# A change to a kernel

A Trainium2 kernel in raw Bass. Each change is traced through the code before it is run; then its result is given, and at the end why.

## The inputs

The reference program's inputs, by name, type and shape:

~~~text
x: float32 [32, 128, 128]
ctx_1024: float32 [32, 77, 128]
g_xattn: float32 [1]
g_ffn: float32 [1]
L0_xattn_w_q: float32 [128, 128]
L0_xattn_w_k: float32 [128, 128]
L0_xattn_w_v: float32 [128, 128]
L0_xattn_w_o: float32 [128, 128]
L0_ffn_sW1: float32 [1, 128, 512]
L0_ffn_sb1: float32 [1, 512]
L0_ffn_sW2: float32 [1, 512, 128]
L0_ffn_sb2: float32 [1, 128]
L0_ffn_rW1: float32 [15, 128, 256]
L0_ffn_rb1: float32 [15, 256]
L0_ffn_rW2: float32 [15, 256, 128]
L0_ffn_rb2: float32 [15, 128]
L0_ffn_gW: float32 [128, 15]
L0_ffn_gb: float32 [15]
~~~

## The kernel

This version passes the check below. Parts that the changes do not touch are left out, as marked.

~~~python
import math
from contextlib import ExitStack
import concourse.bass as bass
from concourse import mybir
P = 128
F32 = mybir.dt.float32
F32R = mybir.dt.float32r
I32 = mybir.dt.int32
U32 = mybir.dt.uint32
ALU = mybir.AluOpType
ACT = mybir.ActivationFunctionType
AX = mybir.AxisListType
EPS = 1e-5
def flamingo_kernel(nc, x, ctxT, g_xattn, g_ffn, wqT, wkT, wvT, woT, w1_chunks, b1_cols, sW2, w2_experts, b2, sb2,
                    gW, gb, ident, picks, consts, out):
    B, S, D = x.shape
    KP = ctxT.shape[1] // B
    KV = KP - 1
    H, DK = 16, 8
# ... lines 20 to 25 left out
    GB = 4
    NG = B // GB
    GT = GB * S
    GK = GB * KP
    EP = gW.shape[1]
    E = EP - 1
    NCH = w1_chunks.shape[1]
    CR, CS = 2, 4
    K = 3
    SCALE = float(DK) ** -0.5
    HALF = NG // 2
    BT = HALF * GT
    BLK = 256
    BC = BLK // P
    NX = NY = 4
    NF = BT * K // BLK
    NT = E + 1
    NB = NF + NT // 2
    NU = 2 * NB
    NW = NT // 2
    SLOTS = NF + NT
    PAIRED = NX - 1
# ... lines 48 to 70 stand in the diff
        return n * (2 * 16 if r == PAIRED else 16)
    def wholes(u):
        return u + 1 - (u + 1) // NX
    with ExitStack() as ctx:
        def sb(name, shape, dt=F32):
            return ctx.enter_context(nc.sbuf_tensor(name, shape, dt))
        def sem(name):
            return ctx.enter_context(nc.semaphore(name))
        x_all = sb("x_all", [P, B, D])
        xn2_all = sb("xn2_all", [P, B, D])
        w2_all = sb("w2_all", [P, E * CR * P])
# ... lines 82 to 87 left out
        w1 = sb("w1", [P, 2, NCH, P], F32R)
# ... lines 89 to 92 left out
        gw_sb = sb("gw_sb", [P, EP])
        gb_bc = sb("gb_bc", [P, E])
        con = sb("con", [P, consts.shape[1]])
        after = con[:, 0:P]
        expert_rows = con[0:EP, P:2 * P]
# ... lines 98 to 111 stand in the diff
        ident_r = sb("ident_r", [P, P], F32R)
        half_pow = sb("half_pow", [P, GB])
# ... lines 114 to 116 left out
        zeros = sb("zeros", [P, 4 * D])
# ... lines 118 to 126 left out
        pair_w1 = sb("pair_w1", [P, 2, CR, P])
# ... lines 128 to 130 left out
        oT = sb("oT", [P, 2, 2 * S])
# ... lines 132 to 134 left out
        x2T = sb("x2T", [P, GT])
# ... lines 136 to 142 left out
        picked = sb("picked", [P, GB, K, E])
        chosen = sb("chosen", [P, 2, GB + 1, EP], F32R)
        seen = sb("seen", [P, 2, EP], F32R)
        placed = sb("placed", [P, GB, K, E])
# ... lines 147 to 161 stand in the diff
        s_hi, s_lo = ([k_flat[:, 2 * m * GT + r * GT:2 * m * GT + (r + 1) * GT] for r in range(2)] for m in range(2))
        picks_raw = xn2_all[KS:KT, 0:10, :].rearrange("p t d -> p (t d)")[:, 0:HQ * GK]
        picks_r = w1_ring[KS:KT].rearrange("p r m c f -> p (r m c f)")[:, 0:HQ * GK]
        w1_now = [w1_ring[:, r] for r in range(PAIRED)]
# ... lines 166 to 168 left out
        x_rows = [raw_flat[:, r * BLK:(r + 1) * BLK].rearrange("p (c d) -> p c d", c=BC) for r in range(NX)]
# ... lines 170 to 172 left out
        y_rows = [y_flat[:, r * BLK:(r + 1) * BLK].rearrange("p (c d) -> p c d", c=BC) for r in range(NY)]
# ... lines 174 to 176 left out
        GBACK = GB * K * D
        back_k = k_flat[:, 4 * GT:4 * GT + 5 * GBACK].bitcast(F32)
        back_q = q_stack[:].bitcast(F32).rearrange("p u g t -> p (u g t)")
        back = [b.rearrange("p (m d) -> p m d", m=GB * K) for b in [v_flat[:, r * GBACK:(r + 1) * GBACK] for r in range(2)]
# ... lines 181 to 183 left out
        psum = ctx.enter_context(nc.psum_tensor("psum", [P, 8, 512], F32))
# ... lines 185 to 203 left out
        rows_in = [sem(f"rows{r}_in") for r in range(NX)]
        w2_in = sem("w2_in")
        pair_w1_in = sem("pair_w1_in")
        rows_out = [sem(f"rows{r}_out") for r in range(NY)]
        back_in = [sem(f"back{j}_in") for j in range(NG - 1)]
        last_in = [sem(f"last{b}_in") for b in range(GB)]
        pads_in = [sem(f"pads{h}_in") for h in range(2)]
        spare_in = sem("spare_in")
# ... lines 212 to 217 left out
        pads_ready = sem("pads_ready")
# ... lines 219 to 254 left out
        t1_done = sem("t1_done")
# ... lines 256 to 278 left out
        counted = sem("counted")
        counts_out = sem("counts_out")
        expanded = sem("expanded")
        back_step = sem("back_step")
        filled_step = sem("filled_step")
# ... lines 284 to 293 stand in the diff
        xs_lo_ready = sem("xs_lo_ready")
        l1_done = sem("l1_done")
# ... lines 296 to 323 left out
        def _(sp):
# ... lines 325 to 369 left out
            def load_w1(p):
# ... lines 371 to 373 left out
                sp.dma_start(w_raw[:, p % 2, 0:ends - p * 4, :], w1_chunks[:, p * 4:ends, :]).then_inc(w_raw_in[p % 2], 16)
            pad_words = {}
            def pad_rows(h, e):
                if e % 2 == 0:
                    pad_words[h, e // 2] = sp.value_load(pad_pair[0:1, h * EP // 2 + e // 2:h * EP // 2 + e // 2 + 1], min_val=0, max_val=(1 << 24) - 1)
# ... lines 379 to 405 stand in the diff
                    sp.wait_ge(q_done, NG)
                    sp.wait_ge(v_done, NG)
                    sp.wait_ge(k_sent, NG * 16)
                part = slice(i * E * CR * P // 3, (i + 1) * E * CR * P // 3)
                sp.dma_start(w2_all[:, part], w2_experts[:, part]).then_inc(w2_in, 16)
# ... lines 411 to 451 left out
            for dst, src in ((gb_bc[:], gb.rearrange("(a e) -> a e", a=1).partition_broadcast(P)),
                             (sb2_bc[:], sb2.partition_broadcast(P)), (gw_sb[:], gW), (con[:], consts), (b1c[:], b1_cols),
                             (w2_shared[:], sW2.rearrange("(c p) d -> p c d", p=P))):
                sp.dma_start(dst, src).then_inc(moe_in, 16)
# ... lines 456 to 464 stand in the diff
                    sp.wait_ge(s_done, t * HG)
                if (t - 2) % 3 == 0 and 2 <= (t - 2) // 3 + 1 < PIECES:
# ... lines 467 to 473 left out
                    load_ctx(g + 3)
                if o == 2 and g + 2 < NG:
# ... lines 476 to 483 stand in the diff
                    sp.wait_ge(pads_ready, 1)
                    for e in range(EP // 2) if t == 27 else range(EP // 2, E):
# ... lines 486 to 513 stand in the diff
                sp.wait_ge(combined, (j + 1) * K)
                sp.dma_start(out[j * GB:(j + 1) * GB, :, :].rearrange("b t d -> t b d"), x_all[:, j * GB:(j + 1) * GB, :]).then_inc(out_done, 16)
            for b in range(GB):
                sp.wait_ge(combined, (NG - 1) * K + (b + 1) * K)
                sp.dma_start(out[B - GB + b, :, :], x_all[:, B - GB + b, :]).then_inc(out_done, 16)
            sp.wait_ge(out_done, (NG - 1 + GB) * 16)
        @block.gpsimd
        def _(pool):
            pool.memset(half_pow[:], -0.5)
            pool.memset(pad_count[:], 0.0)
            pool.memset(zeros[:], 0.0).then_inc(zeroed, 1)
# ... lines 525 to 542 left out
            def scatter(r, first, end):
                half = r // HALF
# ... lines 545 to 592 left out
            def gather(n):
                j, m = divmod(n, GB * K)
                half = j // HALF
                if n == 0:
# ... lines 597 to 610 stand in the diff
            while given < len(later):
# ... lines 612 to 627 left out
        def _(act):
# ... lines 629 to 747 left out
            def lead_rows(u):
                act.wait_ge(turned, u + 1)
                if u >= 2:
                    act.wait_ge(l1_done, (u - 1) * CR)
                nc.scalar.activation(xs_hi[u % 2], psum[:, u % 2, 0:BLK], ACT.Copy).then_inc(xs_hi_ready, 1)
            experts_of = {}
# ... lines 754 to 767 stand in the diff
                for c in range(CR):
                    act.wait_ge(l1_done, u * CR + c + 1)
                    for i, e in enumerate(of):
# ... lines 771 to 788 stand in the diff
            nc.scalar.activation(gelu_probe[:], tanh_g[:], ACT.Gelu)
            for u in range(NU):
                gelu(u)
                if u == 0:
                    onT_leaves(B - 1)
                if 4 <= u < 6:
# ... lines 795 to 809 stand in the diff
                    act.wait_ge(s_l1, (j - 1) * CS)
                nc.scalar.activation(s_hi[j % 2], psum[:, j % 2, :], ACT.Copy).then_inc(s_hi_ready, 1)
            def gelu_shared(j):
                if j >= 2:
                    act.wait_ge(s_l2, j - 1)
                elif j == 0:
                    act.wait_ge(y_ready, NU)
# ... lines 817 to 823 stand in the diff
            lead_shared(0)
# ... lines 825 to 832 left out
        def _(dve):
# ... lines 834 to 911 left out
            def indices(r):
# ... lines 913 to 917 left out
                at = (r - NG + 2) * GB
# ... lines 919 to 931 left out
            def rows(r):
# ... lines 933 to 948 left out
            def gates_of(first, end, exps):
# ... lines 950 to 954 left out
                dve.wait_ge(gate_step, first * 3 + 2)
                nc.vector.scalar_tensor_tensor(gate_of[:, first * GB:end * GB, :], exps[:, :, E:E + K], tanh_g[:, 1:2],
                                               inverse[:, 0:n].unsqueeze(2).broadcast_to([P, n, K]), ALU.mult, ALU.mult).then_inc(gate_step, 1)
            def table(h, step):
                ps = table_ps
                if step == 0:
                    dve.wait_ge(counted, h + 1)
                    nc.vector.tensor_tensor(pad_count[:, 0:E], ps[0:1, 16:16 + E], expert_base[0:1, :], ALU.subtract).then_inc(pads_counted, 1)
                    dve.wait_ge(pads_counted, h + 1)
                    by_pair = pad_count[:].rearrange("a (w k) -> a w k", k=2)
                    nc.vector.scalar_tensor_tensor(pad_pair[:, h * EP // 2:(h + 1) * EP // 2], by_pair[:, :, 1], float(AREA), by_pair[:, :, 0], ALU.mult, ALU.add
                                                   ).then_inc(pads_ready, 1)
                    nc.vector.tensor_copy(counts[:], ps[0:EP, 0:2]).then_inc(counts_out, 1)
                elif step == 1:
# ... lines 969 to 999 stand in the diff
                    dve.wait_ge(l1_done, (u - 1) * CR)
                    nc.vector.tensor_copy(xs_whole, psum[:, u % 2, 0:BLK]).then_inc(xs_lo_ready, 1)
                    return
# ... lines 1003 to 1027 stand in the diff
                    ins = nc.vector.tensor_tensor(y_rows[u % NY][:, i * size:(i + 1) * size, :], got[:, i * size:(i + 1) * size, :],
                                                  b2_all[:, bass.ds(e * D, D)].unsqueeze(1).broadcast_to([P, size, P]), ALU.add)
                ins.then_inc(y_ready, 1)
            heads = v_pad[:].rearrange("p u (s c) -> p u s c", c=VP)
            def ones(u):
                dve.wait_ge(v_zeroed, 2 * u + 1)
                nc.vector.memset(heads[:, u, :, 2 * DK:2 * DK + 1], 1.0)
                nc.vector.memset(heads[:, u, :, VP // 2 + DK + 1:VP // 2 + DK + 2], 1.0).then_inc(v_zeroed, 1)
                dve.wait_ge(v_zeroed, 2 * u + 2)
# ... lines 1037 to 1056 left out
            for t in range(B):
# ... lines 1058 to 1109 left out
                if t == 3:
                    dve.wait_ge(moe_in, MOE_IN)
                    dve.wait_ge(zeroed, 2)
                    nc.vector.tensor_copy(after_r[:], after)
# ... lines 1114 to 1138 stand in the diff
                dve.wait_ge(sb2_scaled, 1)
                group = x_all[:, j * GB:(j + 1) * GB, :]
                nc.vector.tensor_tensor(group, group, sb2_bc[:].unsqueeze(1).broadcast_to([P, GB, D]), ALU.add).then_inc(base_added, 1)
            def combine_last(b):
                j, t = NG - 1, B - GB + b
                dve.wait_ge(last_in[b], K * 16)
# ... lines 1145 to 1147 left out
                for k in range(K):
                    if k >= 1:
                        dve.wait_ge(combined, j * K + b * K + k)
                    nc.vector.scalar_tensor_tensor(x_all[:, t, :], back[j][:, k * GB + b, :], gate_of[:, t, k:k + 1], x_all[:, t, :],
                                                   ALU.mult, ALU.add).then_inc(combined, 1)
# ... lines 1153 to 1172 left out
            for u in range(NU):
# ... lines 1174 to 1199 left out
                if u == 13:
                    place(NG - 1)
                    rows(NG - 1)
                if u == 14:
# ... lines 1204 to 1215 stand in the diff
            def add_shared(j):
                dve.wait_ge(s_l2, j + 1)
# ... lines 1218 to 1220 left out
                nc.vector.tensor_tensor(mixed, psum[:, 4 + j % 2 * 2, :].rearrange("p (b d) -> p b d", b=GB), xn2_all[:, group, :], ALU.add).then_inc(s_mixed, 1)
# ... lines 1222 to 1224 left out
                nc.vector.scalar_tensor_tensor(x_all[:, group, :], mixed, tanh_g[:, 1:2], x_all[:, group, :], ALU.mult, ALU.add).then_inc(s_added, 1)
# ... lines 1226 to 1239 left out
        def _(pe):
# ... lines 1241 to 1359 left out
            def ranks(r):
# ... lines 1361 to 1363 left out
                of = chosen[:, r % 2, 0:GB].rearrange("p b e -> p (b e)")
                ps = rank_ps(r)
# ... lines 1366 to 1371 left out
            def table(h, step):
                ps = table_ps
                if step == 0:
                    pe.wait_ge(route_step, (HALF * (h + 1) - 1) * ROUTE + 8)
                    nc.tensor.matmul(ps[0:2, 16:16 + EP], ones_r[:, 0:2], seen[:, h, :], start=True, stop=True)
                    nc.tensor.matmul(ps[0:EP, 0:2], seen[:, h, :], ones_r[:, 0:2], start=True, stop=True).then_inc(counted, 1)
                elif step == 1:
                    pe.wait_ge(counts_out, h + 1)
# ... lines 1380 to 1403 stand in the diff
            pe.wait_ge(ident_in, 16)
# ... lines 1405 to 1422 left out
            def layer1(u):
# ... lines 1424 to 1426 left out
                else:
                    pe.wait_ge(staged, wholes(u))
                for c in range(CR):
                    if u >= 1:
                        pe.wait_ge(gelu_done, (u - 1) * CR + c + 1)
                    ps = psum[:, 2 + c, 0:BLK]
                    if paired(u):
                        for i in range(2):
                            ins = nc.tensor.matmul(ps[:, i * P:(i + 1) * P], pair_w1[:, i, c, :], xs_whole[:, i * P:(i + 1) * P], start=True, stop=True)
                        ins.then_inc(l1_done, 1)
                        continue
                    nc.tensor.matmul(ps, w1_now[u % NX][:, 0, c, :], xs_hi[u % 2], start=True, stop=False)
                    nc.tensor.matmul(ps, w1_now[u % NX][:, 0, c, :], xs_lo[u % 2], start=False, stop=False)
# ... lines 1440 to 1461 stand in the diff
                g, o = divmod(t, GB)
                ahead = g + 2 < NG
                if t + 1 < B:
# ... lines 1465 to 1546 left out
            def layer1_shared(j):
                pe.wait_ge(s_lo_ready, j + 1)
                for c in range(CS):
# ... lines 1550 to 1553 left out
                    ps = psum[:, (2, 3, 5, 7)[c], :]
# ... lines 1555 to 1579 left out
def kernel(**inputs):
# ... lines 1581 to 1583 left out
    data = {k.replace("L0_xattn_", "").replace("L0_ffn_", ""): np.asarray(v) for k, v in inputs.items()}
# ... lines 1585 to 1590 left out
    experts = data["gW"].shape[1]
# ... lines 1592 to 1597 left out
    rows = np.arange(P)
# ... lines 1599 to 1601 left out
    half = data["x"].shape[0] * data["x"].shape[1] // 2
    size = 256
    per = half // size
    whole, units = half * 3 // size, experts + 1
    real = rows < experts * per
    after = rows[:, None] < rows[None]
    expert_rows = (rows[:, None] == rows[None] // per) & real[None] & (rows[:, None] < experts)
    area = 4096
# ... lines 1610 to 1624 stand in the diff
        a = np.ascontiguousarray(data[name])
        arrays[f"in_{name}"] = a
        args.append(nc.dram_tensor(f"in_{name}", a.shape, mybir.dt.from_np(a.dtype), kind="ExternalInput").ap())
    shape = data["x"].shape
# ... lines 1629 to 1632 left out
~~~

## The check

Each version is built for the chip and then run in the instruction-level simulator with its race detector on. The run must end, and the outputs must be finite and agree with the reference within bounds. A version can fail by a data race, a semaphore race, a deadlock, NaN or inf, wrong values, a read of memory that it has not written, or a refusal by the build. The simulator fills memory that was never written with NaN and refuses most reads of bytes that still belong to an earlier tile.

## Change 1, to the kernel above

~~~diff
--- before.py
+++ after.py
@@ -48,23 +48,20 @@
     assert NF == (NX - 1) * NW and NB % NX == 0
     AREA = 4096
     SPARE = (E - 1) * AREA + BT + 2 * BLK
-    LEAST = BT * K // P
-    UNITS = LEAST + NT
     HALF_ROWS = (E + 1) * AREA
-    OUT_CODES = 128
-    UNIT_CODES = HALF_ROWS // P
-    WHOLE_BOUND = "whole blocks are counted in pairs of units"
-    OUT_BOUND = "results are stored to UNITS and their spares, which OUT_CODES exceeds"
-    assert UNITS + E // 2 * BC + NT <= OUT_CODES
+    EXPERT_BOUND = "a slot holds one of the experts"
+    WORD_BOUND = "codes are at most 8 bits each, three to a word"
+    PAIR_BOUND = "codes of units are at most 9 bits each, two to a word"
     VP = 64
     ROUTE = 8
-    TABLE = 7
+    BACK = 14
+    TABLE = 6
     PIECES = -(-NCH // 4)
     TABLE_AT = HALF * GB + 9
     xd = [nc.dram_tensor(f"rows_by_expert{h}", [HALF_ROWS, D], F32) for h in range(2)]
     qd = nc.dram_tensor("q_split", [2, P, 2, GT], F32)
     kd = nc.dram_tensor("k_split", [2, P, 2, GK], F32)
-    yd = [nc.dram_tensor(f"outs_by_unit{h}", [(OUT_CODES + 1) * P, D], F32) for h in range(2)]
+    yd = [nc.dram_tensor(f"outs_by_block{h}", [NB * BLK, D], F32) for h in range(2)]
     def paired(u):
         return u % NX == PAIRED
     def rounds(r, n):
@@ -98,14 +95,15 @@
         at = 2 * P
         expert_iota = con[:, at:at + E]
         expert_base = con[:, at + E:at + 2 * E]
-        before = con[:, at + 2 * E:at + 3 * E]
-        at += 3 * E
+        at += 2 * E
+        before_rows, through_rows, own_rows, before_units = (con[:, at + i * E:at + (i + 1) * E] for i in range(4))
+        at += 4 * E
         floors = con[:, at:at + 2]
-        pair_vals, unit_vals, expert_vals, one_col = (con[:, at + 2 + i:at + 3 + i] for i in range(4))
-        at += 6
+        pair_vals, unit_vals, expert_vals, odd_unit = ([con[:, at + 2 + i:at + 3 + i] for i in n] for n in (range(3), range(3, 5), range(5, 10), range(10, 11)))
+        at += 13
         slot_iota = con[:, at:at + SLOTS]
         unit_iota = con[:, at + SLOTS:at + SLOTS + NT]
-        spare_outs = con[0:1, at + SLOTS + NT:at + 2 * SLOTS + NT]
+        spare_words = con[0:1, at + SLOTS + NT:at + SLOTS + NT + 3]
         after_r = sb("after_r", [P, P], F32R)
         ones_r = sb("ones_r", [P, P], F32R)
         ident_sb = sb("ident_sb", [P, P])
@@ -147,15 +145,16 @@
         row_of = sb("row_of", [P, NG, GB * K], I32)
         gate_of = sb("gate_of", [P, B, K])
         counts = sb("counts", [EP, 2])
-        filled = sb("filled", [P, 4])
-        slot_of = sb("slot_of", [P, 4])
-        block_at = sb("block_at", [P, SLOTS + NT])
-        block_free = sb("block_free", [1, SLOTS])
-        block_table = sb("block_table", [1, 2 * NW, 3, NX + 1], I32)
+        filled = sb("filled", [P, 3])
+        slot_of = sb("slot_of", [P, 3])
+        block_at = sb("block_at", [P, SLOTS])
+        unit_at = sb("unit_at", [P, NT])
+        block_words = sb("block_words", [1, 2 * NW, 3], I32)
         pad_count = sb("pad_count", [1, EP])
         pad_pair = sb("pad_pair", [1, EP], I32)
-        moved = sb("moved", [P, 2, E])
-        where = x2T[:, 0:GB * HALF // 2 * K * E].rearrange("p (t k e) -> p t k e", k=K, e=E)
+        moved = sb("moved", [P, 2, 3, E])
+        where, past = (m.rearrange("p (t k e) -> p t k e", k=K, e=E) for m in (x2T[:, 0:GB * HALF // 2 * K * E],
+                                                                              oT[:].rearrange("p u t -> p (u t)")[:, 0:GB * HALF // 2 * K * E]))
         move = placed[:].rearrange("p b k e -> p (b k e)")[:, 0:GB * HALF // 2 * K].rearrange("p (t k) -> p t k", k=K)
         back_row = sb("back_row", [P, NG, GB * K], I32)
         k_flat = k_heads[:].rearrange("p u g h b k -> p (u g h b k)")
@@ -284,10 +283,10 @@
         filled_out = sem("filled_out")
         slotted = sem("slotted")
         slot_out = sem("slot_out")
+        unit_found = sem("unit_found")
         at_ready = sem("at_ready")
         table_done = sem("table_done")
         table_ready = sem("table_ready")
-        code_step = sem("code_step")
         staged = sem("staged")
         turned = sem("turned")
         xs_hi_ready = sem("xs_hi_ready")
@@ -379,27 +378,35 @@
                 word = pad_words[h, e // 2]
                 count = word % AREA if e % 2 == 0 else word // AREA
                 sp.dma_start(xd[h][bass.ds(count + e * AREA, P), :], zeros[:, 0:D]).then_inc(pads_in[h], 16)
-            codes = {}
+            words, unit_pairs, experts = {}, {}, {}
             def load_rows(u):
                 half, v = divmod(u, NB)
                 if v == 0:
                     sp.wait_ge(table_ready, TABLE * (half + 1))
                     sp.wait_ge(scattered[half], HALF * GB * K * 16)
                     sp.wait_ge(pads_in[half], E * 16)
-                    sp.wait_ge(spare_in, 4 * 16)
+                    sp.wait_ge(spare_in, 2 * 16)
                 if u == 0:
                     sp.wait_ge(w1_ready, PIECES)
                 if v % NX == 0:
-                    _, codes[u // NX] = nc.values_load_multi_w_load_instructions(block_table[0:1, u // NX, 0:2, :], engines=[mybir.EngineType.SP],
-                                                                                 min_val=0, max_val=UNIT_CODES - 1)
+                    _, (words[u // NX], pairs, experts[u // NX]) = nc.values_load_multi_w_load_instructions(
+                        block_words[0:1, u // NX, :], engines=[mybir.EngineType.SP], min_val=0, max_val=(1 << 24) - 1, skip_runtime_bounds_check_because=WORD_BOUND)
+                    unit_pairs[u // NX] = nc.s_assert_within(pairs, 0, (1 << 18) - 1, skip_runtime_bounds_check_because=PAIR_BOUND)
                 if u >= NX:
                     sp.wait_ge(turned, u - NX + 1)
                 if not paired(u):
-                    code = nc.s_assert_within(codes[u // NX][v % NX], 0, UNIT_CODES // 2 - 1, skip_runtime_bounds_check_because=WHOLE_BOUND)
+                    word = words[u // NX]
+                    code = word % 256 if v % NX == 0 else word // (1 << 8) % 256 if v % NX == 1 else word // (1 << 16)
                     sp.dma_start(x_rows[u % NX], xd[half][bass.ds(code * BLK, BLK), :].rearrange("(p c) d -> p c d", c=BC)).then_inc(rows_in[u % NX], 16)
                     return
+                for code, i in ((unit_pairs[u // NX] % 512, 0), (unit_pairs[u // NX] // 512, 1)):
+                    sp.dma_start(x_rows[PAIRED][:, i, :], xd[half][bass.ds(code * P, P), :]).then_inc(rows_in[PAIRED], 16)
+            def load_pair_w1(q):
+                if q >= 1:
+                    sp.wait_ge(l1_done, q * NX * CR)
                 for i in range(2):
-                    sp.dma_start(x_rows[PAIRED][:, i, :], xd[half][bass.ds(codes[u // NX][PAIRED + i] * P, P), :]).then_inc(rows_in[PAIRED], 16)
+                    e = nc.s_assert_within(experts[q] // (1 << 4 * (PAIRED + i)) % 16, 0, E - 1, skip_runtime_bounds_check_because=EXPERT_BOUND)
+                    sp.dma_start(pair_w1[:, i], w1_chunks[:, bass.ds(e * CR + CS, CR), :]).then_inc(pair_w1_in, 16)
             def load_w2(i):
                 if i == 0:
                     sp.wait_ge(xT_done, NG)
@@ -456,9 +463,6 @@
             for h in range(2):
                 sp.dma_start(xd[h][SPARE:SPARE + BLK, :].rearrange("(p c) d -> p (c d)", c=BC), zeros[:, 0:BC * D]
                              ).then_inc(spare_in, 16)
-            def clear_outs(h):
-                sp.dma_start(yd[h][LEAST * P:UNITS * P, :].rearrange("(p c) d -> p c d", p=P), zeros[:, 0:D].unsqueeze(1).broadcast_to([P, NT, D])
-                             ).then_inc(spare_in, 16)
             for t in range(B):
                 g, o = divmod(t, GB)
                 if t >= 1:
@@ -476,8 +480,6 @@
                     send_q(g + 2)
                 if o == 3 and g + 2 < NG:
                     send_k(g + 2)
-                if t == 8 or t == 12:
-                    clear_outs(t // 4 - 2)
                 if 25 <= t < 28:
                     load_w2(t - 25)
                 if t == 27 or t == 29:
@@ -486,28 +488,28 @@
                         pad_rows(0, e)
             for u in range(NX):
                 load_rows(u)
+            load_pair_w1(0)
             sp.wait_ge(av_done, B - 1)
             sp.dma_start(b2_all, b2.partition_broadcast(P)).then_inc(b2_in, 16)
-            def out_at(u, i=0):
-                return nc.s_assert_within(codes[u // NX][NX + 1 + u % NX + i], 0, OUT_CODES - 1, skip_runtime_bounds_check_because=OUT_BOUND) * P
             def store_rows(u):
-                half = u // NB
+                half, v = divmod(u, NB)
                 sp.wait_ge(y_ready, u + 1)
-                if not paired(u):
-                    sp.dma_start(yd[half][bass.ds(out_at(u), BLK), :].rearrange("(p c) d -> p c d", c=BC), y_rows[u % NY]).then_inc(rows_out[u % NY], 16)
-                    return
-                for i in range(2):
-                    sp.dma_start(yd[half][bass.ds(out_at(u, i), P), :], y_rows[PAIRED][:, i, :]).then_inc(rows_out[PAIRED], 16)
+                at = (NF + v // NX if paired(u) else v - v // NX) * BLK
+                dst = yd[half][at:at + BLK, :].rearrange("(c p) d -> p c d" if paired(u) else "(p c) d -> p c d", c=BC)
+                sp.dma_start(dst, y_rows[u % NY]).then_inc(rows_out[u % NY], 16)
             for u in range(NX, NU):
                 if u == NX:
                     load_rows(u)
                     load_rows(u + 1)
                 if u + 2 < NU:
                     load_rows(u + 2)
+                if u % NX == 2:
+                    load_pair_w1(u // NX)
                 store_rows(u - NY)
-                if 20 <= u < 30:
+                if 18 <= u < 30:
                     sp.wait_ge(pads_ready, 2)
-                    pad_rows(1, u - 20)
+                    for e in range((u - 18) * E // 12, (u - 17) * E // 12):
+                        pad_rows(1, e)
             for u in range(NU - NY, NU):
                 store_rows(u)
             for j in range(NG - 1):
@@ -597,14 +599,14 @@
                     pool.wait_ge(st_done, B * HG)
                     pool.wait_ge(av_done, B)
                 if n % (HALF * GB * K) == 0:
-                    pool.wait_ge(back_step, half * 8 + 8)
+                    pool.wait_ge(back_step, (half + 1) * BACK)
                     for q in range(NY):
-                        pool.wait_ge(rows_out[q], rounds(q, NW * (half + 1)))
+                        pool.wait_ge(rows_out[q], 16 * NW * (half + 1))
                 if j < NG - 1:
                     k, b = divmod(m, GB)
                 else:
                     b, k = divmod(m, K)
-                nc.gpsimd.indirect_dma_start(back[j][:, k * GB + b, :], None, yd[half][0:UNITS * P, :],
+                nc.gpsimd.indirect_dma_start(back[j][:, k * GB + b, :], None, yd[half][:, :],
                                              bass.IndirectOffsetOnAxis(ap=back_row[:, j, b * K + k:b * K + k + 1], axis=0)).then_inc(back_in[j] if j < NG - 1 else last_in[b], 16)
             later = [(NG - 3, m) for m in range(1, GB * K)] + [(r, m) for r in (NG - 2, NG - 1) for m in range(GB * K)]
             given = u = 0
@@ -754,14 +756,13 @@
             def read_experts(q):
                 if q % NW == 0:
                     act.wait_ge(table_ready, TABLE * (q // NW + 1))
-                _, experts_of[q] = nc.values_load_multi_w_load_instructions(block_table[0:1, q, 2, :], engines=[mybir.EngineType.Activation],
-                                                                            min_val=0, max_val=E - 1)
-            def load_pair_w1(q):
-                for i in range(2):
-                    act.dma_start(pair_w1[:, i], w1_chunks[:, bass.ds(experts_of[q][PAIRED + i] * CR + CS, CR), :]).then_inc(pair_w1_in, 16)
+                _, (experts_of[q],) = nc.values_load_multi_w_load_instructions(block_words[0:1, q, 2:3], engines=[mybir.EngineType.Activation],
+                                                                               min_val=0, max_val=(1 << 20) - 1, skip_runtime_bounds_check_because=EXPERT_BOUND)
+            def expert(u, i=0):
+                return nc.s_assert_within(experts_of[u // NX] // (1 << 4 * (u % NX + i)) % 16, 0, E - 1, skip_runtime_bounds_check_because=EXPERT_BOUND)
             def gelu(u):
                 half, v = divmod(u, NB)
-                of = experts_of[u // NX][v % NX:v % NX + 2 if paired(u) else v % NX + 1]
+                of = [expert(u, i) for i in range(2 if paired(u) else 1)]
                 size = BLK // len(of)
                 if u >= 2:
                     act.wait_ge(l2_done, u - 1)
@@ -771,18 +772,10 @@
                         ins = nc.scalar.activation(hid[u % 2][:, c, i * size:(i + 1) * size], psum[:, 2 + c, i * size:(i + 1) * size], ACT.Gelu,
                                                    bias=b1c[:, bass.ds(e * CR + (CS + c), 1)])
                     ins.then_inc(gelu_done, 1)
-            pad_words = {}
-            def pad_rows(h, e):
-                if e % 2 == 0:
-                    pad_words[h, e // 2] = act.value_load(pad_pair[0:1, h * EP // 2 + e // 2:h * EP // 2 + e // 2 + 1], min_val=0, max_val=(1 << 24) - 1)
-                word = pad_words[h, e // 2]
-                count = word % AREA if e % 2 == 0 else word // AREA
-                act.dma_start(xd[h][bass.ds(count + e * AREA, P), :], zeros[:, 0:D]).then_inc(pads_in[h], 16)
             x2T_leaves(NG - 2)
             lead_rows(0)
             lead_rows(1)
             read_experts(0)
-            load_pair_w1(0)
             onT_leaves(B - 2)
             oT_leaves(B - 1)
             act.wait_ge(tanh_done, 1)
@@ -795,15 +788,10 @@
                     apply2(NG - 1, (u - 4) * 2, (u - 3) * 2)
                 if u == 7:
                     x2T_leaves(NG - 1)
-                if u == 18:
-                    act.wait_ge(pads_ready, 2)
-                if u in (18, 20, 22, 24, 26):
-                    pad_rows(1, 10 + (u - 18) // 2)
                 if u + 2 < NU and not paired(u + 2):
                     lead_rows(u + 2)
-                if paired(u) and u + 1 < NU:
+                if u % NX == 1 and u + NX < NU:
                     read_experts(u // NX + 1)
-                    load_pair_w1(u // NX + 1)
             def lead_shared(j):
                 act.wait_ge(s_turned, j + 1)
                 if j >= 2:
@@ -817,7 +805,7 @@
                 else:
                     act.wait_ge(l2_done, NU)
                     for r in range(NY):
-                        act.wait_ge(rows_out[r], rounds(r, 2 * NW))
+                        act.wait_ge(rows_out[r], 16 * 2 * NW)
                 for c in range(CS):
                     act.wait_ge(s_l1, j * CS + c + 1)
                     nc.scalar.activation(hid_s[j % 2][:, c, :], psum[:, (2, 3, 5, 7)[c], :], ACT.Gelu, bias=b1c[:, c:c + 1]).then_inc(s_gelu, 1)
@@ -969,31 +957,24 @@
                     dve.wait_ge(expanded, h + 1)
                     nc.vector.tensor_tensor(filled[:, 0:2], ps[:, 2:4], floors, ALU.is_gt).then_inc(filled_step, 1)
                     dve.wait_ge(filled_step, h + 1)
-                    nc.vector.tensor_tensor(filled[:, 2:3], filled[:, 1:2], filled[:, 0:1], ALU.subtract)
-                    nc.vector.tensor_tensor(filled[:, 3:4], filled[:, 1:2], filled[:, 0:1], ALU.add).then_inc(filled_out, 1)
+                    nc.vector.tensor_tensor(filled[:, 2:3], filled[:, 1:2], filled[:, 0:1], ALU.subtract).then_inc(filled_out, 1)
                 elif step == 2:
                     dve.wait_ge(slotted, h + 1)
-                    nc.vector.scalar_tensor_tensor(moved[:, h, :], ps[:, 16:16 + E], float(P), expert_base, ALU.mult, ALU.subtract).then_inc(table_ready, 1)
-                    nc.vector.tensor_copy(slot_of[:], ps[:, 4:8]).then_inc(slot_out, 1)
+                    nc.vector.tensor_copy(slot_of[:], ps[:, 4:7]).then_inc(slot_out, 1)
+                    to_whole, past_whole, first_past = (moved[:, h, i, :] for i in range(3))
+                    nc.vector.tensor_tensor(to_whole, ps[:, 64:64 + E], expert_base, ALU.subtract).then_inc(table_ready, 1)
+                    nc.vector.tensor_scalar(past_whole, ps[:, 80:80 + E], float(NF * BLK + (NT - 1) * P), None, ALU.add).then_inc(table_ready, 1)
+                    nc.vector.tensor_tensor(first_past, ps[:, 96:96 + E], expert_base, ALU.add).then_inc(table_ready, 1)
                     dve.wait_ge(slot_out, h + 1)
-                    nc.vector.tensor_scalar(block_at[:, 0:SLOTS], slot_iota, slot_of[:, 0:1], filled[:, 0:1], ALU.is_equal, ALU.mult)
-                    nc.vector.tensor_scalar(block_at[:, SLOTS:SLOTS + NT], unit_iota, slot_of[:, 2:3], filled[:, 2:3], ALU.is_equal, ALU.mult).then_inc(at_ready, 1)
+                    nc.vector.tensor_scalar(unit_at[:], unit_iota, slot_of[:, 2:3], filled[:, 2:3], ALU.is_equal, ALU.mult).then_inc(unit_found, 1)
+                    nc.vector.tensor_scalar(block_at[:], slot_iota, slot_of[:, 0:1], filled[:, 0:1], ALU.is_equal, ALU.mult).then_inc(unit_found, 1)
+                    dve.wait_ge(unit_found, 2 * h + 2)
+                    nc.vector.tensor_tensor(unit_at[:], unit_at[:], block_at[:, NF:SLOTS], ALU.add).then_inc(at_ready, 1)
                 else:
                     dve.wait_ge(table_done, h + 1)
-                    code, expert, unit = (ps[0:1, i * SLOTS:(i + 1) * SLOTS] for i in range(3))
-                    def of_wholes(line):
-                        return line[:, 0:NF].rearrange("a (w k) -> a w k", k=PAIRED)
-                    def of_units(line):
-                        return line[:, NF:SLOTS].rearrange("a (w k) -> a w k", k=2)
-                    rows_at, outs_at, expert_at = (block_table[:, h * NW:(h + 1) * NW, i] for i in range(3))
-                    nc.vector.scalar_tensor_tensor(block_free[:], code, 0.0, spare_outs, ALU.is_equal, ALU.mult).then_inc(code_step, 1)
-                    nc.vector.tensor_scalar(rows_at[:, :, 0:PAIRED], of_wholes(code), float(SPARE // BLK), None, ALU.add).then_inc(table_ready, 1)
-                    nc.vector.tensor_scalar(rows_at[:, :, PAIRED:NX + 1], of_units(code), float(SPARE // P), None, ALU.add).then_inc(table_ready, 1)
-                    nc.vector.tensor_scalar(expert_at[:, :, 0:PAIRED], of_wholes(expert), float(E - 1), None, ALU.add).then_inc(table_ready, 1)
-                    nc.vector.tensor_scalar(expert_at[:, :, PAIRED:NX + 1], of_units(expert), float(E - 1), None, ALU.add).then_inc(table_ready, 1)
-                    dve.wait_ge(code_step, h + 1)
-                    nc.vector.tensor_tensor(outs_at[:, :, 0:PAIRED], of_wholes(unit), of_wholes(block_free[:]), ALU.add).then_inc(table_ready, 1)
-                    nc.vector.tensor_tensor(outs_at[:, :, PAIRED:NX + 1], of_units(unit), of_units(block_free[:]), ALU.add).then_inc(table_ready, 1)
+                    for i in range(3):
+                        nc.vector.tensor_scalar(block_words[:, h * NW:(h + 1) * NW, i], ps[0:1, i * NW:(i + 1) * NW], spare_words[:, i:i + 1], None, ALU.add
+                                                ).then_inc(table_ready, 1)
             def trail_rows(u):
                 if paired(u):
                     dve.wait_ge(turned, u + 1)
@@ -1003,25 +984,27 @@
                 dve.wait_ge(xs_hi_ready, wholes(u))
                 nc.vector.tensor_tensor(xs_lo[u % 2], psum[:, u % 2, 0:BLK], xs_hi[u % 2].bitcast(F32), ALU.subtract).then_inc(xs_lo_ready, 1)
             experts_of = {}
+            def expert(u, i=0):
+                return nc.s_assert_within(experts_of[u // NX] // (1 << 4 * (u % NX + i)) % 16, 0, E - 1, skip_runtime_bounds_check_because=EXPERT_BOUND)
             def stage(u):
-                q, at = divmod(u, NX)
+                q = u // NX
                 if u % NB == 0:
                     dve.wait_ge(table_ready, TABLE * (u // NB + 1))
-                if at == 0:
-                    _, experts_of[q] = nc.values_load_multi_w_load_instructions(block_table[0:1, q, 2, :], engines=[mybir.EngineType.DVE],
-                                                                                min_val=0, max_val=E - 1)
+                if u % NX == 0:
+                    _, (experts_of[q],) = nc.values_load_multi_w_load_instructions(block_words[0:1, q, 2:3], engines=[mybir.EngineType.DVE],
+                                                                                   min_val=0, max_val=(1 << 20) - 1, skip_runtime_bounds_check_because=EXPERT_BOUND)
                 if paired(u):
                     return
                 if u >= NX:
                     dve.wait_ge(l1_done, (u - NX + 1) * CR)
-                nc.vector.tensor_copy(w1_now[u % NX], w1[:, :, bass.ds(experts_of[q][at] * CR + CS, CR), :]).then_inc(staged, 1)
+                nc.vector.tensor_copy(w1_now[u % NX], w1[:, :, bass.ds(expert(u) * CR + CS, CR), :]).then_inc(staged, 1)
             def rows_result(u):
                 dve.wait_ge(l2_done, u + 1)
                 if u >= NY:
-                    dve.wait_ge(rows_out[u % NY], rounds(u % NY, u // NY))
+                    dve.wait_ge(rows_out[u % NY], 16 * (u // NY))
                 if u == 0:
                     dve.wait_ge(b2_in, 16)
-                of = experts_of[u // NX][u % NX:u % NX + 2 if paired(u) else u % NX + 1]
+                of = [expert(u, i) for i in range(2 if paired(u) else 1)]
                 size = BC // len(of)
                 got = psum[:, 4 + u % 2 * 2, 0:BLK].rearrange("p (c d) -> p c d", c=BC)
                 for i, e in enumerate(of):
@@ -1114,25 +1097,33 @@
                     start_base()
                     nc.vector.tensor_scalar(sb2_bc[:], sb2_bc[:], tanh_g[:, 1:2], None, ALU.mult).then_inc(sb2_scaled, 1)
             def back_rows(step):
-                half, part = divmod(step, 8)
-                quarter, part = divmod(part, 4)
+                half, part = divmod(step, BACK)
+                quarter, part = divmod(part, BACK // 2)
                 groups = slice(half * HALF + quarter * HALF // 2, half * HALF + (quarter + 1) * HALF // 2)
                 shape = [P, GB * HALF // 2, K, E]
+                to_whole, past_whole, first_past = (moved[:, half, i, :].unsqueeze(1).unsqueeze(1).broadcast_to(shape) for i in range(3))
+                row = row_of[:, groups, :].rearrange("p j (b k) -> p (j b) k", b=GB)
                 dve.wait_ge(table_ready, TABLE * (half + 1))
                 if step == 0:
                     dve.wait_ge(rows_placed, NG)
+                    dve.wait_ge(t1_done, B)
                 if step > 0:
                     dve.wait_ge(back_step, step)
                 if part == 0:
-                    ins = nc.vector.tensor_tensor(where[:], expert_iota.unsqueeze(1).unsqueeze(1).broadcast_to(shape),
+                    ins = nc.vector.tensor_tensor(past, row.unsqueeze(3).broadcast_to(shape), first_past, ALU.is_ge)
+                elif part == 1:
+                    ins = nc.vector.tensor_tensor(past, past, past_whole, ALU.mult)
+                elif part == 2:
+                    ins = nc.vector.tensor_tensor(past, past, to_whole, ALU.add)
+                elif part == 3:
+                    ins = nc.vector.tensor_tensor(where, expert_iota.unsqueeze(1).unsqueeze(1).broadcast_to(shape),
                                                   top_at[:, groups, :, 0:K].rearrange("p j b k -> p (j b) k").unsqueeze(3).broadcast_to(shape), ALU.is_equal)
-                elif part == 1:
-                    ins = nc.vector.tensor_tensor(where[:], where[:], moved[:, half, :].unsqueeze(1).unsqueeze(1).broadcast_to(shape), ALU.mult)
-                elif part == 2:
-                    ins = nc.vector.tensor_reduce(move, where[:], AX.X, ALU.add)
+                elif part == 4:
+                    ins = nc.vector.tensor_tensor(where, where, past, ALU.mult)
+                elif part == 5:
+                    ins = nc.vector.tensor_reduce(move, where, AX.X, ALU.add)
                 else:
-                    ins = nc.vector.tensor_tensor(back_row[:, groups, :].rearrange("p j (b k) -> p (j b) k", b=GB),
-                                                  row_of[:, groups, :].rearrange("p j (b k) -> p (j b) k", b=GB), move, ALU.add)
+                    ins = nc.vector.tensor_tensor(back_row[:, groups, :].rearrange("p j (b k) -> p (j b) k", b=GB), row, move, ALU.add)
                 ins.then_inc(back_step, 1)
             def add_base(j):
                 dve.wait_ge(xn2_ready, (j + 1) * GB)
@@ -1204,12 +1195,12 @@
                     weigh(NG - 1)
                 if 15 <= u < 19:
                     table(1, u - 15)
-                if 21 <= u < 29:
-                    back_rows(u - 21)
+                if 17 <= u < 17 + BACK:
+                    back_rows(u - 17)
                 if NB + 2 <= u < NB + 2 + NG:
                     add_base(u - NB - 2)
-                if NB + 10 <= u < NB + 18:
-                    back_rows(u - NB - 2)
+                if NB + 10 <= u < NB + 10 + BACK:
+                    back_rows(u - NB - 10 + BACK)
             def trail_shared(j):
                 dve.wait_ge(s_hi_ready, j + 1)
                 nc.vector.tensor_tensor(s_lo[j % 2], psum[:, j % 2, :], s_hi[j % 2].bitcast(F32), ALU.subtract).then_inc(s_lo_ready, 1)
@@ -1380,24 +1371,25 @@
                     nc.tensor.matmul(ps[:, 2:4], expert_rows, counts[:], start=True, stop=True).then_inc(expanded, 1)
                 elif step == 2:
                     pe.wait_ge(filled_out, h + 1)
-                    nc.tensor.matmul(ps[:, 16:16 + E], filled[:, 3:4].broadcast_to([P, P]), before, start=True, stop=True)
-                    nc.tensor.matmul(ps[:, 4:8], after, filled[:], start=True, stop=True).then_inc(slotted, 1)
+                    nc.tensor.matmul(ps[:, 4:7], after, filled[:], start=True, stop=True)
+                    whole, unit = (filled[:, i:i + 1].broadcast_to([P, P]) for i in (0, 2))
+                    nc.tensor.matmul(ps[:, 64:64 + E], whole, before_rows, start=True, stop=True)
+                    nc.tensor.matmul(ps[:, 80:80 + E], whole, through_rows, start=True, stop=False)
+                    nc.tensor.matmul(ps[:, 80:80 + E], unit, before_units, start=False, stop=True)
+                    nc.tensor.matmul(ps[:, 96:96 + E], whole, own_rows, start=True, stop=True).then_inc(slotted, 1)
                 else:
                     pe.wait_ge(at_ready, h + 1)
-                    wholes_at, split_at, units_at = block_at[:, 0:NF], block_at[:, NF:SLOTS], block_at[:, SLOTS:SLOTS + NT]
-                    code, expert, unit = (ps[0:1, i * SLOTS:(i + 1) * SLOTS] for i in range(3))
-                    unit_of = slot_of[:, 3:4]
-                    nc.tensor.matmul(code[:, 0:NF], pair_vals, wholes_at, start=True, stop=True)
-                    nc.tensor.matmul(expert[:, 0:NF], expert_vals, wholes_at, start=True, stop=True)
-                    nc.tensor.matmul(unit[:, 0:NF], unit_of, wholes_at, start=True, stop=True)
-                    nc.tensor.matmul(code[:, NF:SLOTS], unit_vals, units_at, start=True, stop=False, skip_group_check=True)
-                    nc.tensor.matmul(code[:, NF:SLOTS], unit_vals, split_at, start=False, stop=False, skip_group_check=True)
-                    nc.tensor.matmul(code[:, NF:SLOTS:2], one_col, split_at[:, 0:NT:2], start=False, stop=True, skip_group_check=True)
-                    nc.tensor.matmul(unit[:, NF:SLOTS], unit_of, units_at, start=True, stop=False, skip_group_check=True)
-                    nc.tensor.matmul(unit[:, NF:SLOTS], unit_of, split_at, start=False, stop=False, skip_group_check=True)
-                    nc.tensor.matmul(unit[:, NF:SLOTS:2], one_col, split_at[:, 0:NT:2], start=False, stop=True, skip_group_check=True)
-                    nc.tensor.matmul(expert[:, NF:SLOTS], expert_vals, units_at, start=True, stop=False, skip_group_check=True)
-                    nc.tensor.matmul(expert[:, NF:SLOTS], expert_vals, split_at, start=False, stop=True, skip_group_check=True).then_inc(table_done, 1)
+                    wholes, pairs, experts = (ps[0:1, i * NW:(i + 1) * NW] for i in range(3))
+                    for k in range(PAIRED):
+                        nc.tensor.matmul(wholes, pair_vals[k], block_at[:, k:NF:PAIRED], start=k == 0, stop=k == PAIRED - 1, skip_group_check=True)
+                    for k in range(2):
+                        nc.tensor.matmul(pairs, unit_vals[k], unit_at[:, k:NT:2], start=k == 0, stop=False, skip_group_check=True)
+                    nc.tensor.matmul(pairs, odd_unit[0], block_at[:, NF + 1:SLOTS:2], start=False, stop=True, skip_group_check=True)
+                    for k in range(PAIRED):
+                        nc.tensor.matmul(experts, expert_vals[k], block_at[:, k:NF:PAIRED], start=k == 0, stop=False, skip_group_check=True)
+                    for k in range(2):
+                        ins = nc.tensor.matmul(experts, expert_vals[PAIRED + k], unit_at[:, k:NT:2], start=False, stop=k == 1, skip_group_check=True)
+                    ins.then_inc(table_done, 1)
             pe.wait_ge(k_weight_in, 16)
             front_k(0)
             front_k(1)
@@ -1440,22 +1432,24 @@
                     nc.tensor.matmul(ps, w1_now[u % NX][:, 1, c, :], xs_hi[u % 2], start=False, stop=True).then_inc(l1_done, 1)
             experts_of = {}
             def read_expert(u):
-                q, at = divmod(u, NX)
                 if u % NB == 0:
                     pe.wait_ge(table_ready, TABLE * (u // NB + 1))
-                if at == 0:
-                    _, experts_of[q] = nc.values_load_multi_w_load_instructions(block_table[0:1, q, 2, :], engines=[mybir.EngineType.PE],
-                                                                                min_val=0, max_val=E - 1)
+                if u % NX == 0:
+                    _, (experts_of[u // NX],) = nc.values_load_multi_w_load_instructions(block_words[0:1, u // NX, 2:3], engines=[mybir.EngineType.PE],
+                                                                                         min_val=0, max_val=(1 << 20) - 1, skip_runtime_bounds_check_because=EXPERT_BOUND)
+            def expert(u, i):
+                return nc.s_assert_within(experts_of[u // NX] // (1 << 4 * (u % NX + i)) % 16, 0, E - 1, skip_runtime_bounds_check_because=EXPERT_BOUND)
             def layer2(u):
                 if u == 0:
                     pe.wait_ge(w2_in, 3 * 16)
                 pe.wait_ge(gelu_done, (u + 1) * CR)
                 if u >= 2:
                     pe.wait_ge(y_ready, u - 1)
+                of = [expert(u, i) for i in range(2 if paired(u) else 1)]
                 for b in range(BC):
                     for c in range(CR):
                         ins = nc.tensor.matmul(psum[:, 4 + u % 2 * 2, b * P:(b + 1) * P], hid[u % 2][:, c, b * P:(b + 1) * P],
-                                               w2_all[:, bass.ds(experts_of[u // NX][u % NX + (b if paired(u) else 0)] * (CR * P) + c * P, P)], start=c == 0, stop=c == CR - 1)
+                                               w2_all[:, bass.ds(of[b % len(of)] * (CR * P) + c * P, P)], start=c == 0, stop=c == CR - 1)
                 ins.then_inc(l2_done, 1)
             turn_max(0)
             for t in range(B):
@@ -1610,15 +1604,16 @@
     first = rows // per * area + rows % per * size
     floors = np.where(real[:, None], first[:, None] + np.array([[P, 0]]), 1 << 24)
     spare = (experts - 1) * area + half + 2 * size
-    vals = np.stack([(first - spare) // size, (first - spare) // P, rows // per - (experts - 1), np.ones(P)], axis=1)
     iota = np.arange(experts)
-    slots = np.concatenate([np.arange(whole), whole + (units - 1 - np.arange(units)) // 2, np.arange(units)])
-    least, first_free = whole - experts // 2, half * 3 // P + units
-    spares = np.concatenate([first_free + 2 * np.maximum(np.arange(whole) - least, 0), first_free + 2 * (whole - least) + np.arange(units)])
+    vals = np.stack([(first - spare) // size * (1 << 8 * k) for k in range(3)] + [(first - spare) // P * (1 << 9 * k) for k in range(2)]
+                    + [(rows // per - (experts - 1)) * (1 << 4 * k) for k in range(5)] + [np.full(P, 1 << 9)], axis=1)
+    places = np.arange(units)
+    slots = np.concatenate([np.arange(whole), whole + places // 2, units - 1 - places,
+                            [sum(spare // size << 8 * k for k in range(3)), sum(spare // P << 9 * k for k in range(2)), sum((experts - 1) << 4 * k for k in range(5))]])
     lines = np.broadcast_to(np.concatenate([iota, iota * area]), (P, 2 * experts))
-    before = rows[:, None] // per < iota[None]
-    data["consts"] = np.concatenate([after, expert_rows, lines, before, floors, vals, np.broadcast_to(np.concatenate([slots, spares]), (P, len(slots) + len(spares)))],
-                                    axis=1).astype(np.float32)
+    of = rows[:, None] // per
+    counted = [size * (of < iota[None]), -size * (of <= iota[None]), size * (of == iota[None]), -P * (of < iota[None])]
+    data["consts"] = np.concatenate([after, expert_rows, lines] + counted + [floors, vals, np.broadcast_to(slots, (P, len(slots)))], axis=1).astype(np.float32)
     nc = bacc.Bacc("TRN2", target_bir_lowering=False, num_devices=1)
     arrays, args = {}, []
     for name in _INS:
~~~

### Trace

1. Hunks in order.
 - Constants: BACK=14, TABLE 7→6, `yd` shrinks to NB*BLK rows.
 - `con` columns are re-cut; `filled` and `slot_of` go to 3 columns. `unit_at`, `block_words` and `moved[P,2,3,E]` are new, and `past` lies over `oT`.
 - `unit_found` replaces `code_step`.
 - SP: packed words are decoded, `load_pair_w1` arrives, and `clear_outs` is gone (spare_in 4→2). Stores go to static rows, and pads(1) run at u=18..29.
 - Pool: waits on back_step and rows_out; the gather covers all of `yd`.
 - ACT: loses its pad and pair_w1 DMAs; experts come from a word.
 - DVE: table steps 1–3, `stage`, `rows_result`, and `back_rows` of 14 steps at u=17 and u=42.
 - PE: new table matmuls and expert decode.
 - Host: the constants.

2. Sizes. NF=(NX-1)*NW with the printed formulas fits B=32, S=128: BT=2048, NF=24, NT=16, E=15, NB=32, NU=64, SLOTS=40. `con` after 2P holds 2E, 4E, 2 floors, 11 vals (3+2+5+1), then 40+16+3 columns. The kernel steps `at` by 2E, 4E and 13, then reads 40, 16 and 3. Host and kernel agree.

3. Do the packed words stay exact in fp32? SPARE=59904, which is 234·256 and 468·128. The whole word is at most 255·65793 = 2^24−1, and its spare constant is 234·65793=15395562. Matmul partial sums reach −234·65536=−15335424, below 2^24 in magnitude. Pair words stay below 2^18 and expert words below 2^20. Rows 120..127 have floors of 1<<24, so their `filled` is 0. Exact, and the largest address is 255·256+256=65536=HALF_ROWS.

4. Is each field where the decoder looks? `block_at[:, k:NF:3]` gives 8 columns with weight 256^k, decoded by %256, //256%256 and //65536. `unit_at[:, k:NT:2]` has weight 512^k. A split block marks places 2m and 2m+1, and `odd_unit`=512 on `block_at[:, NF+1:SLOTS:2]` adds one to the second only. Expert nibbles 0..2 are wholes and 3,4 units; `4 * (u % NX + i)` gives 12 and 16 at u%4=3. These match.

5. Can places collide? Units fill from place 15 down and split blocks from 0 up. With w wholes and n units, 2w+n is at most 62, because each of 15 experts wastes under 128 rows over 6144. So for w≥24, 2(w−24)+n ≤ 14, under 16; for w<24, n ≤ 15. No collision.

6. Accumulation in PSUM. Every start=True clears bits across the bank on the written quadrants (the Trainium skill, "PSUM — Partial Sum Buffer"). In step 2 the pair on 80:95 is back to back: start, then accumulate. In step 3 `wholes`, `pairs` and `experts` each finish before the next group starts. No group is interrupted, and the columns used (111 at most) are fewer than the old 120.

7. PSUM reads against the next writes. DVE reads `ps[:, 4:7]`, 64.., 80.., 96.. after `slotted`. PE step 3 writes `ps[0:1, 0:24]` after `at_ready`. The `at_ready` instruction follows all those reads on DVE and a wait on `unit_found` at 2h+2. VectorE's queue is strict FIFO by the skill, and `unit_found` can reach 2h+2 only once both later instructions finish, so the reads are over. `unit_at` is read in place only after that wait. For half 1, `table_done` protects `block_at` and `unit_at`, and `slotted` protects `filled`.

8. table_ready: three increments in step 2 and three in step 3 make 6 per half, then 12. `block_words` halves are disjoint, and each reader waits for its half: SP in load_rows(0) and (32), ACT at read_experts(0) and (8), DVE in stage, PE in read_expert.

9. Where do results land? Whole v=0,1,2,4 goes to blocks 0,1,2,3, row p*2+c, as it was loaded. Paired v=3 goes to block 24 with "(c p)", so unit i is at 24·256+i·128+p. A row in a whole block moves by 256·W_before−base. This also holds for slots ≥24, since slot 24+m is pair m. A row past the wholes gets 6144+1920−256·W_through−128·U_before plus `to_whole`, which is place 15−U_before offset by row−first_past. The `is_ge` against base+256·w_e selects it, and `where` masks other experts. Correct, and every row gathered from `yd` has been stored.

10. Counts of rows_out: one DMA of 16 per unit, 8 per slot and half, so waits for 128 and 256 are met. DVE waits `16 * (u // NY)` before overwriting y, which serialises the stores on each semaphore. spare_in has two DMAs left and 32 is awaited. pads_in[1]: e ranges at u=18,19,…,29 run 0..1, 1..2, …, 13..15, giving 15 DMAs and 240. Any use of `rounds` on rows_out in left-out lines is not visible.

11. `load_pair_w1`: q=0 after load_rows(0..3); q=1 at u=6 after l1_done≥8, when unit 3 has read `pair_w1`; q=15 at u=62 after 120. Can this stop SP? At u=4q+2 SP has stored through unit 4q−3. layer1(4q−1) needs gelu(4q−2), so l2_done 4q−3 and y_ready 4q−5, whose output slots were stored long before. It can proceed. experts[q] is set before load_rows(4q+4) sets the next.

12. Does SP at u=18 hang on pads_ready≥2? Rows through 20 are loaded and outputs through 14 stored. DVE reaches table(1,0) at u=15, whose y slot needs only store 11. load_rows(32) comes at u=30, after all pads. No cycle.

13. `back_rows`: 17..30 gives steps 0..13, 42..55 gives 14..27; Pool waits for 14 and 28. Gathers of half 0 also need unit 31 stored, so nothing before u=31 can depend on them. `moved` half 0 is ready while table(1) writes half 1. Each in-place step waits for the previous back_step.

14. `past` over `oT`: 360 of 512 columns. Could PE still read `oT`, or ACT still write it? DVE is at u=17 and waits `t1_done` at B. ACT's oT_leaves(B−1) precedes gelu(0), and layer results through l2_done imply that ACT write. PE's attention reads of `oT` feed the routing that rows_placed≥NG already required. Ordered. The final count of `t1_done` and any later alias of `oT` lie in left-out lines. `where` on `x2T` now starts at 17 instead of 21, still after the group-7 routing that consumed it. `move` on `placed` follows rows(NG−1) at u=13.

15. SBUF shrinks: about 364 bytes are added against 1000 removed. Operands are legal: at most one PSUM tensor input per DVE instruction and a same-partition pointer scalar.

16. Nothing found fails. The riskiest new access is `past` on `oT`, closed by the routing chain and `dve.wait_ge(t1_done, B)`; next is SP's rewrite of `pair_w1`, closed by `sp.wait_ge(l1_done, q * NX * CR)`. Remaining doubt sits in left-out aliases and counts. The forecast is a pass.

Verdict before the run: it passes the check (chance of passing: 82 in 100).

### Result

The version passed the check. It also gave the right result on a Trainium2 chip.

## Why change 1 passed

A near version deadlocked:

~~~text
DeadlockException: Deadlock detected!
simulate(): machine quiescent with 6 timeline(s) still parked — deadlock:
  Core 0: SP waits for an instruction of its own.
  Core 0: SP is stuck at I-1457 (EventSemaphore, just before kernel.py:392): pads1_in (Sem144) is 208 and must be >= 240. SP I-1513 (DMACopy, kernel.py:380) would add 16, but comes 10 instructions after this wait, on the same engine; 1 more instruction would add to it.
  Core 0: PE is stuck at I-12575 (EventSemaphore, just before kernel.py:1412): rows0_in (Sem122) is 128 and must be >= 144. SP I-1474 (DMACopy, kernel.py:400) would add 16, but comes 3 instructions after I-1457, where SP is stuck; 7 more instructions would add to it.
[cut]
~~~

From that version to this one:

~~~diff
--- before.py
+++ after.py
@@ -507,7 +507,8 @@
                     load_pair_w1(u // NX)
                 store_rows(u - NY)
-                if 17 <= u < 17 + E:
+                if 18 <= u < 30:
                     sp.wait_ge(pads_ready, 2)
-                    pad_rows(1, u - 17)
+                    for e in range((u - 18) * E // 12, (u - 17) * E // 12):
+                        pad_rows(1, e)
             for u in range(NU - NY, NU):
                 store_rows(u)
~~~

The place that could most easily have broken is SP's own order around unit 32. `load_rows(u + 2)` runs before the pads of the same trip, so the trip u=30 first issues `load_rows(32)`. There v is 0, and SP meets `sp.wait_ge(pads_in[half], E * 16)`, which is 240. Every pad DMA of half 1 must therefore be issued by u=29.

`if 18 <= u < 30` with `range((u - 18) * E // 12, (u - 17) * E // 12)` does this. Its twelve trips issue 1, 1, 1, 2 pads, three times over: 15 DMAs, and 15·16=240.

The near version issued one pad per trip for u=17..31. By u=29 that made 13, or 208, exactly the `pads1_in` value in the message. Pads 13 and 14 belonged to u=30 and 31, behind the wait. The message says the same: SP I-1513 comes after I-1457 on the same engine, and one more instruction would add to it. PE's wait for `rows0_in` at 144 follows: slot 0 has had eight loads (128), and the ninth is unit 32's, SP I-1474, behind the stuck wait.

The deciding rule comes from the code and the message: a queue cannot pass a wait whose remaining increments it issues later itself. The near version on a chip: not run.

The trace in hindsight. The forecast was right. Steps 10 and 12 decided the real risk: 15 pads making 240, and `load_rows(32)` at u=30 "after all pads". Step 16 nevertheless ranked `past` on `oT` and `pair_w1` higher and did not name this wait.

One step is false. Step 14: "`where` on `x2T` now starts at 17 instead of 21". `back_rows` starts at 17, but `where` is first written at `part == 3`, so at u=20; before, it was at u=21.

Step 14 also rested on left-out lines for the attention reads of `oT` and the increments of `t1_done`, and step 12 for where DVE runs `table(1, 0)` within its trip. The pass leaves no failure from these doubts in the simulator run, and the chip gave the right result.

To carry over. When DMAs are spread over the trips of an engine's unrolled loop and a prefetch on that same engine waits for their full count, count those issued before the prefetch's trip, including the order of calls inside it.
